# A change to a kernel

A Trainium2 kernel in raw Bass. Each change is traced through the code before it is run; then its result is given, and at the end why.

## The inputs

From the reference program:

~~~python
kernel_name = 'mk_perceiver_d1_seqx_r4_2d76fa'
~~~

The reference program's inputs, by name, type and shape:

~~~text
x: float32 [64, 32, 256]
ctx_1024: float32 [64, 257, 256]
L0_xattn_w_q: float32 [256, 1024]
L0_xattn_w_k: float32 [256, 1024]
L0_xattn_w_v: float32 [256, 1024]
L0_xattn_w_o: float32 [1024, 256]
L0_attn_Wq: float32 [256, 256]
L0_attn_Wk: float32 [256, 256]
L0_attn_Wv: float32 [256, 256]
L0_attn_Wo: float32 [256, 256]
L0_attn_bo: float32 [256]
L0_ffn_w_gate: float32 [704, 256]
L0_ffn_w_up: float32 [704, 256]
L0_ffn_w_down: float32 [256, 704]
~~~

## The kernel

This version passes the check below. Parts that the changes do not touch are left out, as marked.

~~~python
from contextlib import ExitStack
import concourse.bass as bass
from concourse import mybir
P = 128
ALU = mybir.AluOpType
ACT = mybir.ActivationFunctionType
F32 = mybir.dt.float32
U32 = mybir.dt.uint32
AX_X = mybir.AxisListType.X
LN_EPS = 1e-5
MASK_ADD = -10000.0
NEG_HUGE = -3.0e38
# ... lines 13 to 16 left out
QBLK = 16
class Chain:
    def __init__(self, eng, sem, per_tile):
        self.eng, self.sem, self.per_tile = eng, sem, per_tile
    def begin(self, tile):
        self.base, self.n = tile * self.per_tile, 0
    def __call__(self, ins):
        self.n += 1
        assert self.n <= self.per_tile
        ins.then_inc(self.sem, 1)
        self.eng.wait_ge(self.sem, self.base + self.n)
    def end(self):
        assert self.n == self.per_tile, (self.n, self.per_tile)
def perceiver_layer(nc, x, ctx_1024, xw_q, xw_k, xw_v, xw_o, sw_q, sw_k, sw_v, sw_o, sb_o,
                    w_gate, w_up, w_down, out):
    B, SQ, D = x.shape
    SK = ctx_1024.shape[1]
    XI = xw_q.shape[1]
    F = w_gate.shape[0]
    H = 16
    XD, SD = XI // H, D // H
    N = B * SQ
    T = N // P
    BT = P // SQ
    KD = D // P
    XP = XI // P
    FC = -(-F // P)
    FR = F - (FC - 1) * P
    NB, FB = D // QBLK, F // QBLK
# ... lines 46 to 49 left out
    with ExitStack() as ctx:
        def sb(name, shape, dt=F32):
            return ctx.enter_context(nc.sbuf_tensor(name, shape, dt))
        def sem(name):
            return ctx.enter_context(nc.semaphore(name))
        bank = [ctx.enter_context(nc.psum_tensor(f"bank{i}", [P, 512], F32)) for i in range(4)]
        bank45 = ctx.enter_context(nc.psum_tensor("bank45", [P, 2, 512], F32))
# ... lines 57 to 60 left out
        ident = sb("ident", [P, P])
# ... lines 62 to 67 left out
        wgT = sb("wgT", [P, KD, F])
        wuT = sb("wuT", [P, KD, F])
        wdT = sb("wdT", [P, FC, D])
        neg_half = sb("neg_half", [P, T])
# ... lines 72 to 74 left out
        xall = sb("xall", [P, T, D])
        NBLK = 2 * FC * NB + KD * FB
        WB = -(-NBLK // T)
        WS = WB * QBLK
        w_raw = sb("w_raw", [P, T * WS])
        needs_all_keys = sb("needs_all_keys", [P, 1], mybir.dt.int32)
        w_gate_at, w_up_at, w_down_at = 0, FC * D, 2 * FC * D
        SLAB = BT * SK * D // P
        with ExitStack() as st1:
            def psb(name, shape, dt=F32):
                return st1.enter_context(nc.sbuf_tensor("x_" + name, shape, dt))
            crows = psb("first_keys", [P, T, D])
            stats, mv = psb("ln_stats", [P, T, 6]), psb("ln_mv", [P, T, 2])
            ve, rstd = psb("ln_ve", [P, T]), psb("ln_rstd", [P, T])
# ... lines 89 to 136 left out
            with nc.Block() as block:
                @block.sync
                def _(sp):
# ... lines 140 to 144 left out
                    def load_weight(dst, w, done):
                        sp.dma_start(dst[:], w.rearrange("(c p) n -> p c n", p=P)).then_inc(done, 16)
# ... lines 147 to 153 left out
                    for at, w in ((w_gate_at, w_gate), (w_up_at, w_up)):
                        dst = w_raw[:, at:at + FC * D].rearrange("p (c d) -> p c d", c=FC)
                        sp.dma_start(dst[:, 0:FC - 1, :],
                                     w[0:(FC - 1) * P, :].rearrange("(c p) d -> p c d", p=P)).then_inc(s_w, 16)
                        sp.dma_start(dst[0:FR, FC - 1, :], w[(FC - 1) * P:F, :]).then_inc(s_w, 16)
                    sp.dma_start(w_raw[:, w_down_at:w_down_at + KD * F].rearrange("p (c f) -> p c f", c=KD),
                                 w_down.rearrange("(c p) f -> p c f", p=P)).then_inc(s_w, 16)
                    for dst, w in ((swq, sw_q), (swk, sw_k), (swv, sw_v), (swo, sw_o)):
                        sp.dma_start(dst[:], w.rearrange("(c p) n -> p c n", p=P)).then_inc(s_load, 16)
# ... lines 163 to 169 left out
                def _(pool):
                    def masks():
# ... lines 172 to 174 left out
                        for g in range(HG):
                            rows = slice(g * SQ, (g + 1) * SQ)
# ... lines 177 to 181 left out
                        pool.sem_inc(s_const_ready, 1)
                    def blanks():
# ... lines 184 to 186 left out
                        nc.gpsimd.memset(w_raw[:], 0.0).then_inc(s_zeroed, 1)
# ... lines 188 to 190 left out
                        for g in range(HG):
                            rows = slice(g * SQ, (g + 1) * SQ)
# ... lines 193 to 205 left out
                    for part, (t0, t1) in enumerate(((0, T0), (T0, T))):
                        pool.wait_ge(s_ve, part + 1)
                        nc.gpsimd.tensor_tensor(rstd[:, t0:t1], ve[:, t0:t1], neg_half[:, t0:t1],
                                                ALU.pow).then_inc(s_rstd, 1)
# ... lines 210 to 215 left out
                    pool.sem_inc(s_topsall, 1)
                @block.tensor
                def _(pe):
# ... lines 219 to 251 left out
                    def project_v(t):
                        for half in range(2):
                            for k in range(KD):
                                last = nc.tensor.matmul(bank45[:, half, :], xcT[:, KD + k, :],
                                                        xwv[:, k, half * 512:(half + 1) * 512],
                                                        start=(k == 0), stop=(k == KD - 1))
                        last.then_inc(s_v, 1)
# ... lines 259 to 308 left out
                def _(act):
                    def turned(src):
                        return src.rearrange("p (k n) -> p k n", n=P)
                    def copy_xc(t):
                        act.wait_ge(s_t, t + 1)
                        nc.scalar.copy(xcT[:], turned(bank[1][:])).then_inc(s_tc, 1)
                    def copy_q(t):
                        act.wait_ge(s_q, t + 1)
                        nc.scalar.copy(qT[:].rearrange("p (a j) n -> p a (j n)", a=2), bank67[:]).then_inc(s_qc, 1)
# ... lines 318 to 320 left out
                    def copy_v(t):
                        act.wait_ge(s_v, t + 1)
                        nc.scalar.copy(v[:].rearrange("p (a n) -> p a n", a=2), bank45[:]).then_inc(s_vc, 1)
                    def copy_o(t):
                        act.wait_ge(s_o, t + 1)
                        nc.scalar.copy(oT[:].rearrange("p (a j) n -> p a (j n)", a=2), bank45[:]).then_inc(s_oc, 1)
# ... lines 327 to 339 left out
                def _(dve):
                    def tile_of(buf, t):
                        return buf[:, bass.ds(t, 1), :].rearrange("p o d -> p (o d)")
                    def normalise(t):
                        nc.vector.tensor_scalar(xn[:], tile_of(xall, t), mv[:, bass.ds(t, 1), 0:1].rearrange(
                            "p o e -> p (o e)"), rstd[:, bass.ds(t, 1)], ALU.subtract, ALU.mult)
                        nc.vector.tensor_copy(c_now[:], tile_of(crows, t)).then_inc(s_xn, 1)
                    def spread_k(t):
                        dve.wait_ge(s_k, t + 1)
                        for a in range(2):
                            for i in range(2):
                                rows = slice(i * XD, (i + 1) * XD)
                                last = nc.vector.tensor_copy(
                                    kb[rows, 4 * a:4 * a + 4, :, i, :].rearrange("p j b k -> p (j b) k"),
                                    bank[2 + a][rows, :].rearrange("p (n k) -> p n k", k=SQ))
                        last.then_inc(s_kc, 1)
                    def softmax_shift(t):
# ... lines 357 to 362 left out
                        nc.vector.tensor_tensor(pr[:], pr[:], pm[:].unsqueeze(2).to_broadcast([P, H, SQ]),
                                                ALU.subtract).then_inc(s_sh, 1)
# ... lines 365 to 372 left out
                    def softmax_divide(t):
# ... lines 374 to 378 left out
                        for b in range(BT):
                            rows = slice(b * SQ, (b + 1) * SQ)
                            step(nc.vector.transpose(pT[rows, :, rows], pr[rows, :, :]))
                        dve.sem_inc(s_p, 1)
# ... lines 383 to 390 left out
                    def add_residual(t):
                        dve.wait_ge(s_y, t + 1)
                        nc.vector.tensor_tensor(tile_of(xall, t), bank[1][:, 0:D], tile_of(xall, t),
                                                ALU.add).then_inc(s_x1, 1)
                    dve.sem_inc(s_x1, 1)
                    dve.sem_inc(s_slu, 1)
# ... lines 397 to 399 left out
                    for part, (t0, t1) in enumerate(((0, T0), (T0, T))):
# ... lines 401 to 408 left out
                        dve.sem_inc(s_ve, 1)
# ... lines 410 to 452 left out
                    dve.sem_inc(s_reach, 1)
# ... lines 454 to 456 left out
                    dve.sem_inc(s_tops, 1)
                    dve.wait_ge(s_topsall, 1)
                    fin(nc.vector.tensor_scalar(twice[:], tops_all[:, 0:1], tops_all[:, 1:2], 2.0 * XD ** -0.5,
                                                 ALU.mult, ALU.mult))
# ... lines 461 to 496 stand in the diff
            xnT = psb("xnT_all", [P, KD, N])
            stats = psb("ln_stats", [P, T, 6])
            mv = psb("ln_mv", [P, T, 2])
            ve = psb("ln_ve", [P, T])
# ... lines 501 to 550 left out
            with nc.Block() as block:
                @block.sync
                def _(sp):
                    with failed(sp):
                        sp.dma_start(xall[:], x_dram).then_inc(s_xl, 16)
                        sp.sem_inc(s_yd, 16)
                        with sp.Fori(0, B) as b:
                            sp.wait_ge(s_ct, b + 1)
                            sp.dma_start(rows_c[:, 0:KC - 1, :],
                                         ctx_1024[bass.ds(b, 1), 0:(KC - 1) * P, :].rearrange(
                                             "o (c p) d -> p (o c) d", p=P)).then_inc(s_cl, 16)
                            sp.dma_start(rows_c[0:KR, KC - 1, :],
                                         ctx_1024[bass.ds(b, 1), (KC - 1) * P:SK, :].rearrange(
                                             "o s d -> (o s) d")).then_inc(s_cl, 16)
                            sp.wait_ge(s_yc, b + 2)
                            sp.dma_start(y_scratch[bass.ds(b * SQ, SQ), :], y[:]).then_inc(s_yd, 16)
                        sp.wait_ge(s_yd, 16 * B + 16)
                        sp.dma_start(xnT[:, :, :].rearrange("p k n -> p (k n)").rearrange("p (t d) -> p t d", t=T),
                                     y_scratch.rearrange("(t p) d -> p t d", p=P)).then_inc(s_yl, 16)
                @block.gpsimd
                def _(pool):
                    with failed(pool):
                        pool.wait_ge(s_ve, 1)
                        nc.gpsimd.tensor_tensor(rstd[:], ve[:], neg_half[:], ALU.pow).then_inc(s_rstd, 1)
                @block.tensor
                def _(pe):
                    with failed(pe):
# ... lines 578 to 586 left out
                        pe.sem_inc(s_ct, 1)
# ... lines 588 to 656 left out
                def _(act):
                    with failed(act):
# ... lines 659 to 663 left out
                        act.sem_inc(s_kvc, 1)
                        act.sem_inc(s_yc, 1)
                        with act.Fori(0, B) as b:
                            act.wait_ge(s_ct, b + 2)
                            nc.scalar.copy(ctxT[:], keys[:, :, 0:SK]).then_inc(s_cc, 1)
                            for n in range(NKV):
                                act.wait_ge(s_kv, b * NKV + n + 1)
                                if n < XP:
                                    nc.scalar.copy(kT[:, n, :], bank45[:, n % 2, 0:SK]).then_inc(s_kvc, 1)
# ... lines 673 to 692 left out
                            nc.scalar.copy(y[:], bank67[0:SQ, 1, 0:D]).then_inc(s_yc, 1)
                @block.vector
                def _(dve):
                    with failed(dve):
# ... lines 697 to 705 left out
                        nc.vector.tensor_scalar(ve[:], mv[:, :, 1], LN_EPS, None, ALU.add).then_inc(s_ve, 1)
                        dve.wait_ge(s_rstd, 1)
                        for t in range(T):
                            if t >= 2:
                                dve.wait_ge(s_xt, t - 1)
                            nc.vector.tensor_scalar(xn[:, t % 2, :], xall[:, t, :], mv[:, t, 0:1], rstd[:, t:t + 1],
                                                    ALU.subtract, ALU.mult).then_inc(s_xn, 1)
# ... lines 713 to 716 left out
                        with dve.Fori(0, B) as b:
                            step.begin(b)
                            dve.wait_ge(s_q, b + 1)
                            for half in range(2):
                                rows = slice(half * XD, (half + 1) * XD)
                                nc.vector.tensor_copy(
                                    qz[rows, :, :].rearrange("p (j o) q -> p o j q", o=2)[:, half],
                                    bank[0][rows, 0:XP * SQ].rearrange("p (j q) -> p j q", j=XP)).then_inc(s_qc, 1)
                            for g in range(G):
# ... lines 726 to 735 left out
                                dve.sem_inc(s_p, 1)
                            step.end()
                        dve.wait_ge(s_yl, 16)
                        nc.vector.tensor_tensor(xall[:].rearrange("p t d -> p (t d)"),
                                                xall[:].rearrange("p t d -> p (t d)"),
                                                xnT[:].rearrange("p k n -> p (k n)"), ALU.add).then_inc(s_x1, 1)
                        dve.wait_ge(s_x1, 1)
# ... lines 743 to 750 stand in the diff
            a_kb = psb("a_kblocks", [P, KD, BT, HT, SQ])
            a_v = psb("a_v", [P, D])
            a_s = psb("a_s", [P, H, SQ])
            a_sT = psb("a_sT", [P, H, SQ])
# ... lines 755 to 757 left out
            a_pT = psb("a_pT", [P, H, P])
# ... lines 759 to 761 left out
            f_stats, f_mv, f_ve, f_rstd = psb("f_stats", [P, 6]), psb("f_mv", [P, 4]), psb("f_ve", [P, 1]), \
                psb("f_rstd", [P, 1])
            f_xn = psb("f_xn", [P, D])
            f_pow = psb("f_pow", [P, F])
            f_amax, f_scale, f_inv = psb("f_amax", [P, FB]), psb("f_scale", [P, FB]), psb("f_inv", [P, FB])
            f_xq = psb("f_xq", [P, D])
            f_xqT = psb("f_xqT", [P, KD, P])
            f_th = psb("f_tanh", [P, F])
            f_h = psb("f_h", [P, F])
            f_hn = psb("f_hn", [P, F])
            f_hq = psb("f_hq", [P, F])
# ... lines 773 to 779 stand in the diff
            s_a_qk, s_a_qc, s_a_kb1 = sem("a_q_k1_projected"), sem("a_qT_ready"), sem("a_kblocks1_ready")
            s_a_v, s_a_vc = sem("a_v_projected"), sem("a_v_ready")
            s_a_s, s_a_sh, s_a_e = sem("a_scores"), sem("a_shifted"), sem("a_exp_ready")
            s_a_st, s_a_pd, s_a_pa = sem("a_exp_turned"), sem("a_probsT_dve_ready"), sem("a_probsT_act_ready")
            s_a_o, s_a_oc = sem("a_out"), sem("a_out_ready")
            s_a_ot, s_a_otc = sem("a_out_turned"), sem("a_outT_ready")
            s_a_y, s_a_res, s_x2 = sem("a_y_projected"), sem("a_residual_ready"), sem("x2_ready")
            s_f_ve, s_f_rstd = sem("f_var_ready"), sem("f_rstd_ready")
            s_f_xq, s_f_xt, s_f_xc = sem("f_xq_ready"), sem("f_xq_turned"), sem("f_xqT_ready")
# ... lines 789 to 804 stand in the diff
                    sp.sem_inc(s_stored, 16)
                    with sp.Fori(0, T) as t:
                        sp.wait_ge(s_f_out, t + 1)
                        sp.dma_start(out_dram[:, bass.ds(t, 1), :].rearrange("p o d -> p (o d)"),
                                     f_out[:]).then_inc(s_stored, 16)
                    sp.wait_ge(s_stored, 16 * T + 16)
                @block.gpsimd
                def _(pool):
                    def root(ve, rstd, ready, done, t):
                        pool.wait_ge(ready, t + 1)
                        nc.gpsimd.tensor_tensor(rstd[:], ve[:], neg_half[:, 0:1], ALU.pow).then_inc(done, 1)
                    def residual(t):
# ... lines 817 to 827 stand in the diff
                    steps(pool, step)
                @block.tensor
                def _(pe):
                    pe.wait_ge(s_clear, 2)
# ... lines 832 to 842 left out
                    def turn_h(t):
                        pe.wait_ge(s_f_hq, t + 1)
                        for c in range(FC):
                            m = P if c < FC - 1 else FR
                            last = nc.tensor.transpose(bank45[0:m, c // 4, (c % 4) * P:(c % 4 + 1) * P],
                                                       f_hq[:, c * P:c * P + m], ident[:])
                        last.then_inc(s_f_ht, 1)
                    def turn_xn(t):
                        pe.wait_ge(s_n_xn, t + 1)
                        for k in range(KD):
                            last = nc.tensor.transpose(bank[0][:, k * P:(k + 1) * P], n_xn[:, k * P:(k + 1) * P],
                                                       ident[:])
                        last.then_inc(s_n_xt, 1)
                    def down_product(t, shifted):
# ... lines 857 to 862 stand in the diff
                        last.then_inc(s_f_d, 1)
                    def turn_xq(t, copied):
                        pe.wait_ge(s_a_vc, copied)
                        pe.wait_ge(s_f_xq, t + 1)
                        for k in range(KD):
                            last = nc.tensor.transpose(bank67[:, 1, k * P:(k + 1) * P], f_xq[:, k * P:(k + 1) * P],
                                                       ident[:])
                        last.then_inc(s_f_xt, 1)
                    def gate_up(t):
                        pe.wait_ge(s_f_xc, t + 1)
                        for w, dst, done in ((wgT, bank45, s_f_g), (wuT, bank67, s_f_u)):
                            for k in range(KD):
                                for c0, c1 in ((0, 512), (512, F)):
                                    last = nc.tensor.matmul(dst[:, c0 // 512, 0:c1 - c0], f_xqT[:, k, :],
                                                            w[:, k, c0:c1], start=(k == 0), stop=(k == KD - 1))
                            last.then_inc(done, 1)
                    def values(t):
                        pe.wait_ge(s_a_vc, t + 1)
                        pe.wait_ge(s_a_pd, t + 1)
                        pe.wait_ge(s_a_pa, t + 1)
                        for h in range(H):
# ... lines 884 to 893 stand in the diff
                                last = nc.tensor.matmul(dst, w[:, k, j * P:(j + 1) * P], n_xnT[:, k, :],
                                                        start=(k == 0), stop=(k == KD - 1))
                            if w is swk:
                                last.then_inc(s_a_qk if j else s_a_k0, 1)
                    def project_v(t, hidden):
                        if hidden is not None:
                            pe.wait_ge(s_f_h, hidden)
                        for k in range(KD):
                            last = nc.tensor.matmul(bank67[:, 1, D:2 * D], n_xnT[:, k, :], swv[:, k, :],
                                                    start=(k == 0), stop=(k == KD - 1))
                        last.then_inc(s_a_v, 1)
                    def turn_o(t):
                        pe.wait_ge(s_a_oc, t + 1)
                        for k in range(KD):
                            last = nc.tensor.transpose(bank[0][:, k * P:(k + 1) * P], a_o[:, k * P:(k + 1) * P],
                                                       ident[:])
                        last.then_inc(s_a_ot, 1)
                    def output(t):
                        pe.wait_ge(s_a_otc, t + 1)
                        for k in range(KD):
# ... lines 914 to 940 stand in the diff
                @block.scalar
                def _(act):
                    act.wait_ge(s_clear, 2)
                    def turned(src, n):
                        return src.rearrange("p (k n) -> p k n", n=P)[:, 0:n, :]
                    def copy_h(t):
                        act.wait_ge(s_f_ht, t + 1)
                        src = bank45[:].rearrange("p a (c n) -> p (a c) n", n=P)
                        nc.scalar.copy(f_hqT[0:FR, FC - 1, :], src[0:FR, FC - 1, :])
                        nc.scalar.copy(f_hqT[:, 0:FC - 1, :], src[:, 0:FC - 1, :]).then_inc(s_f_hc, 1)
                    def copy_xn(t):
                        act.wait_ge(s_n_xt, t + 1)
                        nc.scalar.copy(n_xnT[:], turned(bank[0][:, :], KD)).then_inc(s_n_xc, 1)
                    def exp(t):
                        act.wait_ge(s_a_sh, t + 1)
                        nc.scalar.activation(a_s[:], a_s[:], ACT.Exp).then_inc(s_a_e, 1)
                    def copy_xq(t):
                        act.wait_ge(s_f_xt, t + 1)
                        nc.scalar.copy(f_xqT[:], turned(bank67[:, 1, :], KD)).then_inc(s_f_xc, 1)
                    def scatter(t):
                        act.wait_ge(s_a_st, t + 1)
                        for b in (2, 3):
                            rows = slice(b * SQ, (b + 1) * SQ)
                            last = nc.scalar.copy(a_pT[rows, :, rows], a_sT[rows, :, :])
                        last.then_inc(s_a_pa, 1)
                    def tanh(t):
                        act.wait_ge(s_f_g, t + 1)
                        nc.scalar.activation(f_th[:], bank45[:].rearrange("p a n -> p (a n)")[:, 0:F], ACT.Tanh,
                                             scale=0.5).then_inc(s_f_th, 1)
                    def copy_qk(t):
                        act.wait_ge(s_a_qk, t + 1)
                        nc.scalar.copy(a_qT[:], turned(bank[3][:, :], KD)).then_inc(s_a_qc, 1)
# ... lines 973 to 976 left out
                        last.then_inc(s_a_kb1, 1)
                    def copy_v(t):
                        act.wait_ge(s_a_v, t + 1)
                        nc.scalar.copy(a_v[:], bank67[:, 1, D:2 * D]).then_inc(s_a_vc, 1)
# ... lines 981 to 999 stand in the diff
                            copy_oT(t)
                        if project:
                            copy_v(t + 1)
# ... lines 1003 to 1024 stand in the diff
                        a_step(nc.vector.scalar_tensor_tensor(
                            out=a_s[:], in0=bank[2][:].rearrange("p (h k) -> p h k", h=H), scalar=D ** -0.5,
                            in1=causal[:].unsqueeze(1).to_broadcast([P, H, SQ]), op0=ALU.mult, op1=ALU.add))
# ... lines 1028 to 1044 stand in the diff
                        a_step(nc.vector.tensor_reduce(a_sum[:], a_s[:], AX_X, ALU.add))
                        dve.wait_ge(s_a_st, t + 1)
                        for b in (0, 1):
                            rows = slice(b * SQ, (b + 1) * SQ)
                            last = nc.vector.tensor_copy(a_pT[rows, :, rows], a_sT[rows, :, :])
                        last.then_inc(s_a_pd, 1)
                        a_step(nc.vector.reciprocal(a_inv[:], a_sum[:]))
                    def add_out(t):
                        dve.wait_ge(s_f_d, t + 1)
# ... lines 1054 to 1059 stand in the diff
                            in1=bank45[:].rearrange("p a n -> p (a n)")[:, 0:F], op0=ALU.add, op1=ALU.mult))
                        dve.wait_ge(s_f_u, t + 1)
                        nc.vector.scalar_tensor_tensor(
                            out=f_h[:], in0=f_h[:], scalar=0.5,
                            in1=bank67[:].rearrange("p a n -> p (a n)")[:, 0:F], op0=ALU.mult,
                            op1=ALU.mult).then_inc(s_f_h, 1)
                    def divide(t):
                        dve.wait_ge(s_a_o, t + 1)
                        nc.vector.tensor_tensor(a_o[:].rearrange("p (h d) -> p h d", h=H),
                                                bank[1][:, 0:D].rearrange("p (h d) -> p h d", h=H),
                                                a_inv[:].unsqueeze(2).to_broadcast([P, H, SD]),
                                                ALU.mult).then_inc(s_a_oc, 1)
                    def scale_h(t):
                        dve.wait_ge(s_f_h, t + 1)
                        scale_blocks(nc, f_step, blocks(f_h[:]), blocks(f_hn[:]), f_amax[:], f_scale[:], f_inv[:], FB)
                    def spread_k(t):
                        dve.wait_ge(s_a_k0, t + 1)
                        nc.vector.tensor_tensor(
                            a_kb[:, 0],
                            bank[2][:, 0:P].rearrange("p (b k) -> p b k", b=BT).unsqueeze(2)
                            .to_broadcast([P, BT, HT, SQ]),
                            head_rows[:].unsqueeze(1).unsqueeze(3).to_broadcast([P, BT, HT, SQ]),
                            ALU.mult).then_inc(s_a_kb0, 1)
                    def add_y(t):
                        dve.wait_ge(s_a_y, t + 1)
                        dve.wait_ge(s_a_res, t + 1)
                        a_step(nc.vector.tensor_tensor(tile_of(t), bank[1][:, 0:D], a_res[:], ALU.add))
                        dve.sem_inc(s_x2, 1)
                        a_step.end()
# ... lines 1089 to 1122 stand in the diff
    nc.vector.tensor_scalar(mv[:, 0:1], stats[:, 1:2], stats[:, 4:5], 0.5, ALU.add, ALU.mult)
    nc.vector.tensor_scalar(mv[:, 1:2], stats[:, 1:2], stats[:, 4:5], 0.5, ALU.subtract, ALU.mult)
    step(nc.vector.tensor_scalar(mv[:, 2:3], stats[:, 2:3], stats[:, 5:6], 1.0 / n, ALU.add, ALU.mult))
    step(nc.vector.scalar_tensor_tensor(out=mv[:, 3:4], in0=mv[:, 1:2], scalar=mv[:, 1:2], in1=mv[:, 2:3],
                                        op0=ALU.mult, op1=ALU.add))
def scale_blocks(nc, step, w, xn, amax, scale, inv, nb):
    step(nc.vector.tensor_reduce(amax, w, AX_X, ALU.max, apply_absolute_value=True))
    step(nc.vector.tensor_scalar(scale, amax, 1.0 / 6.0, 1e-12, ALU.mult, ALU.max))
    step(nc.vector.reciprocal(inv, scale))
    step(nc.vector.tensor_tensor(xn, w, inv.unsqueeze(2).to_broadcast([P, nb, QBLK]), ALU.mult))
def round_blocks(nc, step, xn, p2, scale, nb, out, done):
    flat = xn.rearrange("p n e -> p (n e)")
    step(nc.vector.tensor_scalar(p2.bitcast(U32), flat.bitcast(U32), EXPONENT_BITS, None, ALU.bitwise_and))
    step(nc.vector.tensor_scalar(p2, p2, 1.0, ROUND_MAGIC, ALU.max, ALU.mult))
    step(nc.vector.scalar_tensor_tensor(out=flat, in0=flat, scalar=BELOW_ONE, in1=p2, op0=ALU.mult, op1=ALU.add))
    step(nc.vector.tensor_tensor(flat, flat, p2, ALU.subtract))
    nc.vector.tensor_tensor(out, xn, scale.unsqueeze(2).to_broadcast([P, nb, QBLK]), ALU.mult).then_inc(done, 1)
# ... lines 1140 to 1142 left out
def kernel(**inputs):
# ... lines 1144 to 1149 left out
    for name in _INS:
        a = _np.ascontiguousarray(inputs[name])
        arrays[f"in_{name}_dram"] = a
        args.append(nc.dram_tensor(f"in_{name}_dram", a.shape, _mybir.dt.from_np(a.dtype), kind="ExternalInput").ap())
    for i, (shape, dtype) in enumerate(_OUTS):
        dt = _mybir.dt.from_np(_np.dtype(dtype))
        args.append(nc.dram_tensor(f"out_{i}_dram", shape, dt, kind="ExternalOutput").ap())
# ... lines 1157 to 1160 left out
~~~

## The check

Each version is built for the chip and then run in the instruction-level simulator with its race detector on. The run must end, and the outputs must be finite and agree with the reference within bounds. A version can fail by a data race, a semaphore race, a deadlock, NaN or inf, wrong values, a read of memory that it has not written, or a refusal by the build. The simulator fills memory that was never written with NaN and refuses most reads of bytes that still belong to an earlier tile.

## Change 1, to the kernel above

~~~diff
--- before.py
+++ after.py
@@ -461,36 +461,6 @@
                     fin(nc.vector.tensor_scalar(needs_all_keys[:], twice[:], SCORE_ROOM, 0.0, ALU.is_le,
                                                  ALU.is_equal))
                     fin.end()
-            s_wt, s_wtc = sem("weights_turned"), sem("weights_copied")
-            groups = []
-            for at, dst in ((w_gate_at, wgT), (w_up_at, wuT)):
-                for k in range(KD):
-                    for c0, c1 in ((0, 4), (4, FC)):
-                        n = min(c1 * P, F) - c0 * P
-                        groups.append(([(at + c * D + k * P, P, min(P, F - c * P), (c - c0) * P)
-                                        for c in range(c0, c1)], P, n, dst[:, k, c0 * P:c0 * P + n]))
-            for c0 in range(0, FC, 2):
-                for rows, cs in ((P, [c for c in (c0, c0 + 1) if F - c * P >= P]),
-                                 (FR, [c for c in (c0, c0 + 1) if F - c * P < P])):
-                    if cs:
-                        groups.append(([(w_down_at + k * F + c * P, rows, P, (i * KD + k) * P)
-                                        for i, c in enumerate(cs) for k in range(KD)], rows, len(cs) * D,
-                                       wdT[0:rows, cs[0]:cs[-1] + 1, :].rearrange("p c d -> p (c d)")))
-            with nc.Block() as block:
-                @block.tensor
-                def _(pe):
-                    for n, (parts, rows, width, dst) in enumerate(groups):
-                        if n >= 4:
-                            pe.wait_ge(s_wtc, n - 3)
-                        for src, m, r, col in parts:
-                            last = nc.tensor.transpose(bank[n % 4][0:m, col:col + r], w_raw[0:r, src:src + m],
-                                                       ident[0:r, 0:r])
-                        last.then_inc(s_wt, 1)
-                @block.scalar
-                def _(act):
-                    for n, (parts, rows, width, dst) in enumerate(groups):
-                        act.wait_ge(s_wt, n + 1)
-                        nc.scalar.copy(dst, bank[n % 4][0:rows, 0:width]).then_inc(s_wtc, 1)
         with ExitStack() as st1:
             def psb(name, shape, dt=F32):
                 return st1.enter_context(nc.sbuf_tensor("g_" + name, shape, dt))
@@ -743,8 +713,8 @@
         with ExitStack() as st2:
             def psb(name, shape, dt=F32):
                 return st2.enter_context(nc.sbuf_tensor(name, shape, dt))
-            n_stats, n_mv, n_ve, n_rstd = psb("n_stats", [P, 6]), psb("n_mv", [P, 4]), psb("n_ve", [P, 1]), \
-                psb("n_rstd", [P, 1])
+            n_stats, n_mv, n_ve, n_rstd = psb("n_stats", [P, T, 6]), psb("n_mv", [P, T, 2]), psb("n_ve", [P, T]), \
+                psb("n_rstd", [P, T])
             n_xn = psb("n_xn", [P, D])
             n_xnT = psb("n_xnT", [P, KD, P])
             a_qT = psb("a_qT", [P, KD, P])
@@ -773,7 +743,8 @@
             f_hqT = psb("f_hqT", [P, FC, P])
             f_out = psb("f_out", [P, D])
             s_clear = sem("pads_cleared")
-            s_n, s_a, s_f = sem("n_dve_steps"), sem("a_dve_steps"), sem("f_dve_steps")
+            s_n, s_a = sem("n_dve_steps"), sem("a_dve_steps")
+            s_fx, s_f = sem("x_dve_steps"), sem("f_dve_steps")
             s_n_ve, s_n_rstd, s_n_xn = sem("n_var_ready"), sem("n_rstd_ready"), sem("n_xn_ready")
             s_n_xt, s_n_xc = sem("n_xn_turned"), sem("n_xnT_ready")
             s_a_k0, s_a_kb0 = sem("a_k0_projected"), sem("a_kblocks0_ready")
@@ -789,16 +760,65 @@
             s_f_g, s_f_u, s_f_th, s_f_h = sem("f_gate"), sem("f_up"), sem("f_tanh_ready"), sem("f_hidden_ready")
             s_f_hq, s_f_ht, s_f_hc = sem("f_hq_ready"), sem("f_hq_turned"), sem("f_hqT_ready")
             s_f_d, s_f_out, s_stored = sem("f_down"), sem("f_out_ready"), sem("out_stored")
-            N_STEPS, A_STEPS, F_STEPS = 3, 5, 3 + 1 + 8 + 1 + 8
+            A_STEPS, X_STEPS, F_STEPS = 5, 3 + 1 + 8, 1 + 8
             def steps(eng, step):
-                step(-1, False, True, False, False)
-                step(0, True, True, False, False)
-                step(1, True, True, True, False)
-                with eng.Fori(2, T - 1) as t:
-                    step(t, True, True, True, True)
-                step(T - 1, True, False, True, True)
-                step(T, False, False, True, True)
-                step(T + 1, False, False, False, True)
+                for t in range(-1, 3):
+                    step(t, True, t >= 0, t >= 1, t >= 2, False)
+                with eng.Fori(3, T - 1) as t:
+                    step(t, True, True, True, True, True)
+                for t in range(T - 1, T + 3):
+                    step(t, False, t < T, t <= T, t <= T + 1, True)
+            s_wt, s_wtc = sem("weights_turned"), sem("weights_copied")
+            groups = []
+            for at, dst in ((w_gate_at, wgT), (w_up_at, wuT)):
+                for k in range(KD):
+                    for c0, c1 in ((0, 4), (4, FC)):
+                        n = min(c1 * P, F) - c0 * P
+                        groups.append(([(at + c * D + k * P, P, min(P, F - c * P), (c - c0) * P)
+                                        for c in range(c0, c1)], P, n, dst[:, k, c0 * P:c0 * P + n]))
+            for c0 in range(0, FC, 2):
+                for rows, cs in ((P, [c for c in (c0, c0 + 1) if F - c * P >= P]),
+                                 (FR, [c for c in (c0, c0 + 1) if F - c * P < P])):
+                    if cs:
+                        groups.append(([(w_down_at + k * F + c * P, rows, P, (i * KD + k) * P)
+                                        for i, c in enumerate(cs) for k in range(KD)], rows, len(cs) * D,
+                                       wdT[0:rows, cs[0]:cs[-1] + 1, :].rearrange("p c d -> p (c d)")))
+            with nc.Block() as block:
+                @block.tensor
+                def _(pe):
+                    for n, (parts, rows, width, dst) in enumerate(groups):
+                        if n >= 4:
+                            pe.wait_ge(s_wtc, n - 3)
+                        for src, m, r, col in parts:
+                            last = nc.tensor.transpose(bank[n % 4][0:m, col:col + r], w_raw[0:r, src:src + m],
+                                                       ident[0:r, 0:r])
+                        last.then_inc(s_wt, 1)
+                @block.scalar
+                def _(act):
+                    for n, (parts, rows, width, dst) in enumerate(groups):
+                        act.wait_ge(s_wt, n + 1)
+                        nc.scalar.copy(dst, bank[n % 4][0:rows, 0:width]).then_inc(s_wtc, 1)
+                @block.vector
+                def _(dve):
+                    step = Chain(dve, s_n, 3)
+                    step.begin(0)
+                    for t in range(T):
+                        last = nc.vector.bn_stats(n_stats[:, t, :], xall[:, t, :])
+                    step(last)
+                    for t in range(T):
+                        last = nc.vector.bn_aggr(n_mv[:, t, :], n_stats[:, t, :])
+                    step(last)
+                    step(nc.vector.tensor_scalar(n_ve[:], n_mv[:, :, 1], LN_EPS, None, ALU.add))
+                    dve.sem_inc(s_n_ve, 1)
+                    dve.wait_ge(s_n_rstd, 1)
+                    nc.vector.tensor_scalar(n_xn[:], xall[:, 0, :], n_mv[:, 0, 0:1], n_rstd[:, 0:1], ALU.subtract,
+                                            ALU.mult).then_inc(s_n_xn, 1)
+                @block.gpsimd
+                def _(pool):
+                    nc.gpsimd.memset(a_pT[:], 0.0).then_inc(s_clear, 1)
+                    nc.gpsimd.memset(f_hqT[:], 0.0).then_inc(s_clear, 1)
+                    pool.wait_ge(s_n_ve, 1)
+                    nc.gpsimd.tensor_tensor(n_rstd[:], n_ve[:], neg_half[:], ALU.pow).then_inc(s_n_rstd, 1)
             with nc.Block() as block:
                 @block.sync
                 def _(sp):
@@ -817,11 +837,9 @@
                         pool.wait_ge(s_a_sh, t + 1)
                         nc.gpsimd.tensor_tensor(a_res[:], xall[:, bass.ds(t, 1), :].rearrange("p o d -> p (o d)"),
                                                 bo_rows[:], ALU.add).then_inc(s_a_res, 1)
-                    def step(t, attend, project, gate, down):
-                        if gate:
+                    def step(t, project, attend, norm, gate, down):
+                        if norm:
                             root(f_ve, f_rstd, s_f_ve, s_f_rstd, t - 1)
-                        if project:
-                            root(n_ve, n_rstd, s_n_ve, s_n_rstd, t + 1)
                         if attend:
                             pool.wait_ge(s_clear, 2)
                             residual(t)
@@ -857,6 +875,8 @@
                         pe.wait_ge(s_f_hc, t + 1)
                         if shifted is not None:
                             pe.wait_ge(s_a_sh, shifted)
+                        else:
+                            pe.wait_ge(s_f_out, t)
                         for c in range(FC):
                             last = nc.tensor.matmul(bank[2][:, 0:D], f_hqT[:, c, :], wdT[:, c, :],
                                                     start=(c == 0), stop=(c == FC - 1))
@@ -884,10 +904,12 @@
                             last = nc.tensor.matmul(bank[1][:, h * SD:(h + 1) * SD], a_pT[:, h, :],
                                                     a_v[:, h * SD:(h + 1) * SD], start=True, stop=True)
                         last.then_inc(s_a_o, 1)
-                    def project_qk(t, added):
+                    def project_qk(t, added, shifted):
                         pe.wait_ge(s_n_xc, t + 1)
                         if added is not None:
                             pe.wait_ge(s_f_out, added)
+                        elif shifted is not None:
+                            pe.wait_ge(s_a_sh, shifted)
                         for w, j, dst in ((swk, 0, bank[2][:, 0:P]), (swq, 0, bank[3][:, 0:P]),
                                           (swq, 1, bank[3][:, P:2 * P]), (swk, 1, bank[3][:, 2 * P:3 * P])):
                             for k in range(KD):
@@ -914,27 +936,27 @@
                             last = nc.tensor.matmul(bank[1][:, 0:D], a_oT[:, k, :], swo[:, k, :],
                                                     start=(k == 0), stop=(k == KD - 1))
                         last.then_inc(s_a_y, 1)
-                    def step(t, attend, project, gate, down):
+                    def step(t, project, attend, norm, gate, down):
+                        if gate:
+                            turn_xq(t - 2, t + 1 if attend else T)
                         if attend:
                             scores(t)
-                        if down:
-                            turn_h(t - 2)
                         if project:
                             turn_xn(t + 1)
                         if down:
-                            down_product(t - 2, t + 1 if attend else None)
+                            turn_h(t - 3)
                         if gate:
-                            turn_xq(t - 1, t + 1 if attend else T)
-                            gate_up(t - 1)
+                            gate_up(t - 2)
+                        if down:
+                            down_product(t - 3, t + 1 if attend else None)
+                        if project:
+                            project_qk(t + 1, t - 2 if down else None, t + 1 if attend else None)
                         if attend:
                             pe.wait_ge(s_x2, t + 1)
                             values(t)
-                        if project:
-                            project_qk(t + 1, t - 1 if down else None)
-                        if attend:
                             turn_o(t)
                         if project:
-                            project_v(t + 1, t if gate else None)
+                            project_v(t + 1, t - 1 if gate else None)
                         if attend:
                             output(t)
                     steps(pe, step)
@@ -981,19 +1003,19 @@
                     def copy_oT(t):
                         act.wait_ge(s_a_ot, t + 1)
                         nc.scalar.copy(a_oT[:], turned(bank[0][:, :], KD)).then_inc(s_a_otc, 1)
-                    def step(t, attend, project, gate, down):
-                        if down:
-                            copy_h(t - 2)
+                    def step(t, project, attend, norm, gate, down):
+                        if gate:
+                            copy_xq(t - 2)
                         if project:
                             copy_xn(t + 1)
+                        if down:
+                            copy_h(t - 3)
                         if attend:
                             exp(t)
                         if gate:
-                            copy_xq(t - 1)
+                            tanh(t - 2)
                         if attend:
                             scatter(t)
-                        if gate:
-                            tanh(t - 1)
                         if project:
                             copy_qk(t + 1)
                         if attend:
@@ -1003,22 +1025,19 @@
                     steps(act, step)
                 @block.vector
                 def _(dve):
-                    nc.vector.memset(a_pT[:], 0.0).then_inc(s_clear, 1)
-                    nc.vector.memset(f_hqT[:], 0.0).then_inc(s_clear, 1)
                     dve.sem_inc(s_x2, 1)
-                    dve.wait_ge(s_clear, 2)
-                    n_step = Chain(dve, s_n, N_STEPS)
                     a_step = Chain(dve, s_a, A_STEPS)
+                    x_step = Chain(dve, s_fx, X_STEPS)
                     f_step = Chain(dve, s_f, F_STEPS)
                     def tile_of(t):
                         return xall[:, bass.ds(t, 1), :].rearrange("p o d -> p (o d)")
                     def blocks(a):
                         return a.rearrange("p (n e) -> p n e", e=QBLK)
-                    def statistics(t, chain, stats, mv, ve, done):
-                        chain.begin(t)
-                        chain(nc.vector.bn_stats(stats[:], tile_of(t)))
-                        variance(nc, chain, stats, mv)
-                        nc.vector.tensor_scalar(ve[:], mv[:, 3:4], LN_EPS, None, ALU.add).then_inc(done, 1)
+                    def statistics(t):
+                        x_step.begin(t)
+                        x_step(nc.vector.bn_stats(f_stats[:], tile_of(t)))
+                        variance(nc, x_step, f_stats, f_mv)
+                        nc.vector.tensor_scalar(f_ve[:], f_mv[:, 3:4], LN_EPS, None, ALU.add).then_inc(s_f_ve, 1)
                     def shift(t):
                         a_step.begin(t)
                         dve.wait_ge(s_a_s, t + 1)
@@ -1028,17 +1047,20 @@
                         a_step(nc.vector.tensor_reduce(a_m[:], a_s[:], AX_X, ALU.max))
                         nc.vector.tensor_tensor(a_s[:], a_s[:], a_m[:].unsqueeze(2).to_broadcast([P, H, SQ]),
                                                 ALU.subtract).then_inc(s_a_sh, 1)
-                    def normalise_f(t):
+                    def normalise_f(t, turned):
                         dve.wait_ge(s_f_rstd, t + 1)
-                        f_step(nc.vector.tensor_scalar(f_xn[:], tile_of(t), f_mv[:, 0:1], f_rstd[:], ALU.subtract,
+                        x_step(nc.vector.tensor_scalar(f_xn[:], tile_of(t), f_mv[:, 0:1], f_rstd[:], ALU.subtract,
                                                        ALU.mult))
                         xv = blocks(f_xn[:])
-                        scale_blocks(nc, f_step, xv, xv, f_amax[:, 0:NB], f_scale[:, 0:NB], f_inv[:, 0:NB], NB)
-                        round_blocks(nc, f_step, xv, f_pow[:, 0:D], f_scale[:, 0:NB], NB, blocks(f_xq[:]), s_f_xq)
+                        scale_blocks(nc, x_step, xv, xv, f_amax[:, 0:NB], f_scale[:, 0:NB], f_inv[:, 0:NB], NB)
+                        if turned is not None:
+                            dve.wait_ge(s_f_xt, turned)
+                        round_blocks(nc, x_step, xv, f_pow[:, 0:D], f_scale[:, 0:NB], NB, blocks(f_xq[:]), s_f_xq)
+                        x_step.end()
                     def normalise_n(t):
-                        dve.wait_ge(s_n_rstd, t + 1)
-                        nc.vector.tensor_scalar(n_xn[:], tile_of(t), n_mv[:, 0:1], n_rstd[:], ALU.subtract,
-                                                ALU.mult).then_inc(s_n_xn, 1)
+                        nc.vector.tensor_scalar(n_xn[:], tile_of(t),
+                                                n_mv[:, bass.ds(t, 1), 0:1].rearrange("p o e -> p (o e)"),
+                                                n_rstd[:, bass.ds(t, 1)], ALU.subtract, ALU.mult).then_inc(s_n_xn, 1)
                     def sums(t):
                         dve.wait_ge(s_a_e, t + 1)
                         nc.vector.transpose(a_sT[:], a_s[:]).then_inc(s_a_st, 1)
@@ -1054,6 +1076,7 @@
                         dve.wait_ge(s_stored, 16 * t + 16)
                         nc.vector.tensor_tensor(f_out[:], bank[2][:, 0:D], tile_of(t), ALU.add).then_inc(s_f_out, 1)
                     def hidden(t):
+                        f_step.begin(t)
                         dve.wait_ge(s_f_th, t + 1)
                         f_step(nc.vector.scalar_tensor_tensor(
                             out=f_h[:], in0=f_th[:], scalar=1.0,
@@ -1089,34 +1112,30 @@
                     def round_h(t):
                         round_blocks(nc, f_step, blocks(f_hn[:]), f_pow[:], f_scale[:], FB, blocks(f_hq[:]), s_f_hq)
                         f_step.end()
-                    def step(t, attend, project, gate, down):
+                    def step(t, project, attend, norm, gate, down):
+                        if project and attend:
+                            normalise_n(t + 1)
+                        if norm:
+                            statistics(t - 1)
                         if attend:
                             shift(t)
-                        if gate:
-                            statistics(t - 1, f_step, f_stats, f_mv, f_ve, s_f_ve)
-                        if project:
-                            statistics(t + 1, n_step, n_stats, n_mv, n_ve, s_n_ve)
-                            n_step.end()
-                        if gate:
-                            normalise_f(t - 1)
-                        if project:
-                            normalise_n(t + 1)
+                        if norm:
+                            normalise_f(t - 1, t - 1 if gate else None)
                         if attend:
                             sums(t)
                         if down:
-                            add_out(t - 2)
+                            add_out(t - 3)
                         if gate:
-                            hidden(t - 1)
+                            hidden(t - 2)
+                            scale_h(t - 2)
+                        if project:
+                            spread_k(t + 1)
                         if attend:
                             divide(t)
                         if gate:
-                            scale_h(t - 1)
-                        if project:
-                            spread_k(t + 1)
+                            round_h(t - 2)
                         if attend:
                             add_y(t)
-                        if gate:
-                            round_h(t - 1)
                     steps(dve, step)
 def variance(nc, step, stats, mv):
     n = 256
~~~

### Trace

1. The hunks in order.
 - The weight-turning Block (s_wt, s_wtc, `groups`, bank[0..3], w_raw) leaves its old place.
 - n_stats, n_mv, n_ve and n_rstd grow to T columns.
 - s_fx is added.
 - N_STEPS goes; X_STEPS=12, F_STEPS=9. `steps` becomes a deeper pipeline with flags project, attend, norm, gate, down.
 - The weight Block returns inside st2, with DVE statistics for all tiles, the first n_xn, Pool memsets of a_pT and f_hqT, and one pow.
 - Pool `step` drops the n root.
 - PE: `down_product` gains a wait on s_f_out; `project_qk` gains `shifted`; `step` is reordered, with lags t-2 and t-3.
 - ACT `step` is reordered.
 - DVE: memsets go, the chain is split, `normalise_f` gains a wait on s_f_xt, `normalise_n` reads column t, `hidden` begins f_step, and `step` is reordered.

2. Chain counts. x_step per tile: bn_stats 1, variance 2, xn 1, scale_blocks 4, round_blocks 4, which is 12 = 3+1+8. f_step: hidden 1, scale_h 4, round_h 4, which is 9 = 1+8. The n chain makes three calls against 3. All `end` assertions hold.

3. Moved weight Block. Does w_raw survive to it? It is allocated outside every inner stack, and the printed lines of the g_ stage do not write it. wgT, wuT and wdT are first read in the last Block. The a_pT and f_hqT clears sit in a Block before their readers, and s_clear reaches 2, so the PE and ACT waits pass. The pow operands n_ve, neg_half and n_rstd are all [P,T] in SBUF, which is legal on Pool. n_ve is waited for by `step` before `sem_inc(s_n_ve)`. Growth is a few bytes times T per partition.

4. Pipeline start. Step -1: project only. turn_xn(0) waits s_n_xn>=1, which the earlier Block supplied; DVE skips `normalise_n` because attend is false, then spread_k(0). Step 0: normalise_n(1) overwrites n_xn. Has turn_xn(0) read it? DVE passed spread_k(0), which waits s_a_k0>=1, raised by project_qk(0) after s_n_xc>=1, so the read is finished. The next statistic tile: norm first holds at t=1, statistics(0) after add_y(0). Ordered.

5. Could the new order deadlock at middle t? PE needs s_f_xq>=t-1, from DVE step t-1. DVE normalise_f(t-1) waits s_f_xt>=t-1, raised by turn_xq(t-2), first in PE step t. ACT copy_xq(t-2) is first, copy_xn(t+1) follows turn_xn(t+1), copy_h(t-3) follows turn_h(t-3). project_qk waits s_f_out>=t-2, given by add_out(t-3), which waits only s_f_d from the down_product before it and a store. No cycle appears.

6. Bank 2. Scores(t) are read by shift(t). down_product(t-3) waits s_a_sh>=t+1. project_qk(t+1) waits s_f_out>=t-2, so add_out(t-3) has read. With down false, it waits s_a_sh>=t+1 instead. In the tail, down_product(T-3) waits s_f_out>=T-3, so add_out(T-4) has read. Closed by the added waits.

7. Bank45. PE step t runs, for down and gate: turn_h(t-3), then gate_up(t-2). turn_h writes `bank45[0:m, c // 4, ...]`; gate_up writes `dst[:, c0 // 512, 0:c1 - c0]` with dst = bank45. The only reader of the turned h is ACT: `nc.scalar.copy(f_hqT[:, 0:FC - 1, :], src[:, 0:FC - 1, :]).then_inc(s_f_hc, 1)`. Does gate_up wait for it? Its single wait is `pe.wait_ge(s_f_xc, t + 1)`, here s_f_xc>=t-1, raised by copy_xq(t-2).

8. ACT step t is copy_xq(t-2), copy_xn(t+1), copy_h(t-3). So copy_xq(t-2), which raises s_f_xc to t-1, is issued before copy_h(t-3). Numbers at t=3, the first trip with down (range(-1,3) has t>=2 for gate and down False; the Fori starts with both True): turn_xq(1); ACT copy_xq(1) makes s_f_xc=2; PE scores(3), turn_xn(4), turn_h(0) writes bank45; gate_up(1) waits s_f_xc>=2, already met, and overwrites bank45. copy_h(0) waits s_f_ht>=1 and only then starts reading. The wait on s_f_hc sits in `down_product(t - 3)`, which PE now reaches after gate_up. Before the change, down_product came ahead of gate_up and ACT ran copy_h before copy_xq, so both edges existed.

9. Could another wait between turn_h and gate_up cover it? The PE `step` prints them adjacent. The waits of scores and turn_xn come before turn_h(0), so they cannot imply a read of what turn_h writes. Nothing orders ACT's read against PE's write. The Trainium skill's PSUM page says a TensorE write and a ScalarE read of one bank and quadrant at once is a collision, and any two engines need a semaphore by bank. This one stands on every trip from t=3.

10. Bank67, half 1. Middle: turn_xq(t-2) overwrites up(t-3), and project_v(t) in step t-1 waited s_f_h>=t-2, so hidden(t-3) has read. At step T the project wait is absent, but turn_o(T-1) waited s_a_oc>=T, and divide(T-1) follows scale_h(T-3), which waits s_f_h. At step T+1, turn_xq(T-1,T) waits s_a_vc>=T and s_f_xq>=T. The latter comes from normalise_f(T-1), ahead of hidden(T-2) on DVE. PE's remaining waits in step T are s_f_hq>=T-2, s_f_xc>=T-1, s_f_hc>=T-2 and s_f_out>=T-3, none after hidden(T-2). hidden(T-2) reads bank67 unordered with the transposes: a second race, later.

11. Weighing. Counts, startup, bank 2 and the absence of a cycle close. At least two unordered PSUM pairs remain; the earliest is gate_up(t-2) over copy_h(t-3) in bank45 at t=3, certain on any schedule since no edge exists. The overwritten hidden activations would also give wrong values, but the race detector meets the pair first. The forecast is a data race.

Verdict before the run: it fails with a data race (chance of passing: 3 in 100).

### Result

The version failed with a data race.

~~~text
PsumBankConflict: PSUM bank conflict (core 0): Activation READ(bank45) and the earlier PE WRITE(bank45) both use PSUM bank 4, partitions 0-31, and nothing orders them: the earlier instruction is PE instruction #1750 and engine Activation is only synchronized with PE instructions through #1749.
Prior Instruction I-1963 :  PE Matmult wait:S[f_xqT_ready]>=R[PE_tmp_1932] out=[dt.float32@bank45_set:[[1024, 128], [1, 512]]] in=[dt.float32@wgT_set:[[1408, 128], [1, 512]], dt.float32@f_xqT_set:[[256, 128], [1, 128]]] start_tensor_calc=True stop_tensor_calc=False tile_size=(128, 128) tile_position=(0, 0) 
Current Instruction I-2257 : ACT TensorCopy out=[dt.float32@f_hqT_set:[[768, 128], [1, 640]]] in=[dt.float32@bank45_set:[[1024, 128], [1, 640]]]  update:S[f_hqT_ready]++1
~~~

## Trying a fix

Steps 7 to 9 found it: the PE Matmult waiting on f_xqT_ready is `gate_up`, the Activation READ(bank45) updating f_hqT_ready is `copy_h`. PE needs s_f_hc before `gate_up`. Step 10's bank67 race is mended too, with s_f_h ahead of `turn_xq`.

~~~diff
--- before.py
+++ after.py
@@ -939,4 +939,6 @@
                     def step(t, project, attend, norm, gate, down):
                         if gate:
+                            if down:
+                                pe.wait_ge(s_f_h, t - 2)
                             turn_xq(t - 2, t + 1 if attend else T)
                         if attend:
@@ -946,4 +948,5 @@
                         if down:
                             turn_h(t - 3)
+                            pe.wait_ge(s_f_hc, t - 2)
                         if gate:
                             gate_up(t - 2)
~~~

`copy_h(t - 3)` raises s_f_hc to t-2 and needs only `turn_h(t - 3)` and earlier transposes, so the wait before `gate_up` can be met. `hidden(t - 3)`, in the previous DVE step, raises s_f_h to t-2, which covers `turn_xq` in step T+1 as well. Neither wait closes a cycle, and no count changes. The remaining risk is a hazard in the reordered stages or left-out lines, such as `scores`, hidden by the early stop. Chance of passing: 88 in 100.

The patched version passed the check.

The run confirms that with both waits in place the check ends clean; no chip run was made. The patch cures both faults. It gives up the overlap of `gate_up` with `copy_h` and keeps the deeper pipeline. The s_f_h wait is needed only at step T+1. At T+2 gate is false, so that wait is not issued, and the s_f_hc wait only repeats the one in `down_product`. Neither wait was tested alone, so the run does not prove that each is needed.

## Why change 1 failed

The Trainium skill's PSUM page gives the rule: a TensorE write and a ScalarE or VectorE read of one bank and quadrant must be ordered, whichever columns they touch. Before the change, `down_product`, with its wait on s_f_hc, ran ahead of `gate_up`.

The rule also decides step 10's pair in bank67. In the middle trips `project_v` supplies the wait on s_f_h. After the last projection no such wait is left, and at T+1 the transposes could meet the read of `hidden(T - 2)`.

A chip would be exposed as well: the page reports an error and wrong data on overlap, and an early matmul would replace the turned values.

The trace in hindsight. The forecast was right, by the true cause. Steps 7 to 9 decided it.

Three slips change nothing:
- Step 6, "With down false, it waits s_a_sh>=t+1 instead": at t=-1 attend is false, so both arguments are None and there is no such wait.
- Step 8, "already met": ScalarE issues `copy_xq(1)` first, but nothing shows it complete when `gate_up(1)` waits. The missing edge does not need it.
- Step 9, "on every trip from t=3": the pair stands for t=3 to T+1. At T+2 gate is false.

Step 3's view of w_raw partly rests on left-out lines.

The result confirms the bank45 pair. Step 10's second race, `turn_xq(T-1)` against `hidden(T-2)`, is sound by the code, but no run reported it. The patched version closes it with `pe.wait_ge(s_f_h, t - 2)`, which asks for T-1 at step T+1, the value that `hidden(T-2)` gives.

To carry over. When pipeline stages are reordered across engines, recheck each PSUM bank shared by two stages: the next writer must still be ordered after the last read, by a wait on the reader's semaphore or through a chain of other waits, because the wait that did this may sit in a stage that has moved behind the writer. Repeat this for the tail trips, where flags switch waits off.
